# A change to a kernel

A Trainium2 kernel in raw Bass. Each change is traced through the code before it is run; then its result is given, and at the end why.

## The inputs

From the reference program:

~~~python
kernel_name = 'mk_xattn_ffn_d2_seqx_r8_9327f2'
~~~

The reference program's inputs, by name, type and shape:

~~~text
x: float32 [128, 64, 128]
ctx_1024: float32 [128, 64, 128]
L0_xattn_Wq: float32 [128, 128]
L0_xattn_bq: float32 [128]
L0_xattn_Wo: float32 [128, 128]
L0_xattn_bo: float32 [128]
L0_ffn_centroids: float32 [64, 128]
L0_ffn_expert_biases: float32 [64]
L0_ffn_Ws_up: float32 [128, 64]
L0_ffn_Ws_down: float32 [64, 128]
L0_ffn_W_up: float32 [64, 128, 64]
L0_ffn_W_down: float32 [64, 64, 128]
L1_xattn_Wq: float32 [128, 128]
L1_xattn_bq: float32 [128]
L1_xattn_Wk: float32 [128, 128]
L1_xattn_bk: float32 [128]
L1_xattn_Wv: float32 [128, 128]
L1_xattn_bv: float32 [128]
L1_xattn_Wo: float32 [128, 128]
L1_xattn_bo: float32 [128]
L1_ffn_weight: float32 [128, 128]
L1_ffn_ln_gamma: float32 [128]
L1_ffn_ln_beta: float32 [128]
~~~

## The kernel

This version passes the check below. Parts that the changes do not touch are left out, as marked.

~~~python
from contextlib import ExitStack
import numpy as np
import concourse.bass as bass
from concourse import mybir
F32 = mybir.dt.float32
F32R = mybir.dt.float32r
BF16 = mybir.dt.bfloat16
F16 = mybir.dt.float16
I32 = mybir.dt.int32
ALU = mybir.AluOpType
ACT = mybir.ActivationFunctionType
AX = mybir.AxisListType
P = 128
S = 64
D = 128
TILES = 64
H = 16
HD = D // H
# ... lines 19 to 24 left out
BIG = 1e10
SENTINEL = 3.0e38
def at_least(eng, sem, value):
    if isinstance(value, int) and value <= 0:
        return
    eng.wait_ge(sem, value)
def wait_apart(eng, sem, value, idle):
    at_least(eng, sem, value)
    if not isinstance(value, int):
        eng.sem_inc(idle, 1)
def pipeline(eng, count, lag, unroll, step):
# ... lines 36 to 38 left out
    with eng.Fori(first // unroll, count // unroll) as g:
# ... lines 40 to 43 left out
def live(t, lag, count):
    return not isinstance(t, int) or 0 <= t - lag < count
def in_order(stages, count):
    def step(t, r):
        for stage, lag in stages:
            if live(t, lag, count):
                stage(t - lag, (r - lag) % 4)
    return step
def setup(nc, cst, dram, sem):
    landed = sem("s_landed")
    made = sem("s_made")
    done = sem("s_done")
    bias = sem("s_bias")
    with ExitStack() as mem:
# ... lines 58 to 68 stand in the diff
        loads += [(w1[:, k, :], dram[name]) for k, name in enumerate(("Wq1", "Wk1", "Wv1", "Wo1"))]
# ... lines 70 to 76 stand in the diff
        wabs = mem.enter_context(nc.sbuf_tensor("s_wabs", [P, 1], F32))
        wrec = mem.enter_context(nc.sbuf_tensor("s_wrec", [P, 1], F32))
        pw = mem.enter_context(nc.psum_tensor("s_pw", [P, 4, P], F32))
        w_turned = sem("s_w_turned")
        w_chain = sem("s_w_chain")
        zeroed = sem("s_zeroed")
        spectral_loads = [(cst["fbias"][64 * b:64 * b + 1, k, :], dram[name].unsqueeze(0))
                        for b in range(2) for k, name in ((0, "bq1"), (1, "bk1"), (3, "bv1"))]
        with nc.Block() as block:
            @block.gpsimd
            def _(pool):
                nc.gpsimd.memset(cst["fbias"][:], 0.0).then_inc(zeroed, 1)
            @block.sync
            def _(sp):
                with nc.allow_non_contiguous_dma("biases by column, 128 words each"):
                    for dst, src in loads:
                        sp.dma_start(dst, src).then_inc(landed, 16)
                    sp.wait_ge(zeroed, 1)
                    for dst, src in spectral_loads:
                        sp.dma_start(dst, src).then_inc(landed, 16)
            @block.vector
            def _(dve):
                nc.vector.memset(cst["mhalf"][:], -0.5)
                nc.vector.memset(cst["ones"][:], 1.0)
                nc.vector.memset(onerow[:], 1.0).then_inc(made, 1)
# ... lines 102 to 109 stand in the diff
                nc.vector.tensor_scalar(cst["fbias"][:], cst["fbias"][:], float(S), None, ALU.mult)
                dve.wait_ge(w_turned, 1)
                nc.vector.tensor_copy(cst["w1T"][:], pw[:]).then_inc(done, 1)
                nc.vector.tensor_reduce(wabs[:], wt_raw[:], AX.X, ALU.add, apply_absolute_value=True).then_inc(w_chain, 1)
                dve.wait_ge(w_turned, 2)
                nc.vector.tensor_scalar(cst["beta"][:], pbias[:, 256:257], 1.0 / (D * D), None, ALU.mult).then_inc(w_chain, 1)
                dve.wait_ge(w_chain, 2)
                nc.vector.tensor_scalar(wrec[:], cst["beta"][:], 1e-5, None, ALU.add).then_inc(w_chain, 1)
                dve.wait_ge(w_chain, 3)
                nc.vector.reciprocal(wabs[:], wrec[:]).then_inc(w_chain, 1)
                dve.wait_ge(w_chain, 4)
                nc.vector.tensor_scalar(cst["wt"][:], wt_raw[:], wabs[:], 1.5 * 2 ** 23, ALU.mult, ALU.add).then_inc(w_chain, 1)
                dve.wait_ge(w_chain, 5)
                nc.vector.tensor_scalar(cst["wt"][:], cst["wt"][:], 1.5 * 2 ** 23, 1.0, ALU.subtract, ALU.min).then_inc(w_chain, 1)
# ... lines 124 to 127 left out
            def _(pe):
                pe.wait_ge(made, 2)
                pe.wait_ge(landed, 16 * (len(loads) + len(spectral_loads)))
                nc.tensor.transpose(pbias[:, P:P + E], cent[:], cst["ident"][0:E, 0:E])
                nc.tensor.matmul(pbias[:, 0:P], bqB[:], cst["Wo"][:], start=True, stop=False)
                nc.tensor.matmul(pbias[:, 0:P], onerow[:], borow[:], start=False, stop=True).then_inc(bias, 1)
                for k in range(4):
                    ins = nc.tensor.transpose(pw[:, k, :], w1[:, k, :], cst["ident"][:])
# ... lines 136 to 138 left out
                nc.tensor.matmul(pbias[:, 256:257], cst["ones"][:], wabs[:], start=True, stop=True).then_inc(w_turned, 1)
def attention(nc, cst, dram, x, ctxT, x_res, sem, n_tiles=TILES):
    peeled = 16
    pieces = n_tiles // 4 - peeled // 4
    piece = PAIRS * P // pieces
    with ExitStack() as mem:
        def sb(name, shape, dt=F32):
            return mem.enter_context(nc.sbuf_tensor(name, shape, dt))
        def psum(name, shape, dt=F32):
            return mem.enter_context(nc.psum_tensor(name, shape, dt))
        st = sb("a_stats", [P, 2, 6])
        mv = sb("a_mv", [P, 2, 2])
        ve = sb("a_ve", [P, 2, 1])
# ... lines 152 to 160 stand in the diff
        pT = sb("pT", [P, 2, 8, P])
        mx = sb("mx", [P, 2, H])
        rden = sb("rden", [P, 2, H])
        o = sb("o", [P, 2, H, HD])
        oT = sb("oT", [P, 2, P])
        pt_in = psum("pt_in", [P, 4, P])
        pj = psum("pj", [P, 4, P])
        ps = psum("ps", [P, H, S])
        ppT = psum("ppT", [P, 8, P])
        po = psum("po", [P, 512])[:, 0:144].rearrange("p (h d) -> p h d", d=9)
        pb = psum("pb", [P, 4, P])
        loaded = [sem(f"a_loaded{r}") for r in range(4)]
        stats = sem("a_stats_done")
        mean_var = sem("a_mean_var")
        rstd_done = sem("a_rstd_done")
        normed = sem("a_normed")
        biased = sem("a_biased")
        turned = sem("a_turned")
# ... lines 179 to 185 stand in the diff
        exped = sem("a_exped")
        p_turned = sem("a_p_turned")
        p_out = sem("a_p_out")
        weighed = sem("a_weighed")
        recip = sem("a_recip")
        scaled = sem("a_scaled")
        o_turned = sem("a_o_turned")
        o_out = sem("a_o_out")
        wo_done = sem("a_wo_done")
        added = sem("a_added")
        preset = sem("a_preset")
        raw_padded = sem("a_raw_padded")
# ... lines 198 to 208 stand in the diff
                def step(t, r):
                    if not live(t, 0, n_tiles):
                        return
                    wait_apart(sp, projected, t - 3, idle["sp"])
                    wait_apart(sp, stats, 2 * (t - 3), idle["sp"])
                    sp.dma_start(x_res[:, bass.ds(t, 1), :], x[bass.ds(t, 1)].rearrange("a p d -> p a d")).then_inc(loaded[r], 16)
                    sp.dma_start(xcT[:, r, 1, :], ctxT[:, bass.ds(t * P, P)]).then_inc(loaded[r], 16)
                    if isinstance(t, int) and t in weight_loads:
                        at_least(sp, raw_padded, 1)
                        for dst, src in weight_loads[t]:
                            sp.dma_start(dst, src).then_inc(raw_landed, 16)
                weight_loads = {
                    5: [(raw[:, 0, 0:E // 2 * P].rearrange("p (e f) -> p e f", f=FH), dram["W_up"].rearrange("e d f -> d e f"))],
                    8: [(raw[64 * k:64 * k + 64, 1, 0:E // 2 * P].rearrange("f (j d) -> f j d", d=D),
                         dram["W_down"].rearrange("(j k) f d -> k f j d", k=2)[k]) for k in range(2)],
                    9: [(raw[:, 0, E // 2 * P:E // 2 * P + FH], dram["Ws_up"]), (raw[0:FH, 1, E // 2 * P:], dram["Ws_down"])],
                }
                pipeline(sp, n_tiles, peeled, 4, step)
                sp.wait_ge(raw_landed, 16 * 5)
            @block.vector
            def _(dve):
# ... lines 230 to 234 left out
                    wait_apart(dve, stats, 2 * t + 1, idle["dve"])
                    nc.vector.bn_aggr(mv[:, r % 2, :], st[:, r % 2, :]).then_inc(stats, 1)
                def norm(t, r):
                    at_least(dve, rstd_done, 2 * t + 2)
                    at_least(dve, turned, t - 1)
                    nc.vector.tensor_scalar(xn[:, r % 2, :], x_res[:, bass.ds(t, 1), :], mv[:, r % 2, 0:1],
                                            rstd[:, r % 2, :], ALU.subtract, ALU.mult).then_inc(normed, 1)
                def row_max(t, r):
                    at_least(dve, scored, t + 1)
                    nc.vector.tensor_reduce(mx[:, r % 2, :], ps[:], AX.X, ALU.max).then_inc(maxed, 1)
                def shift(t, r):
                    at_least(dve, maxed, t + 1)
                    at_least(dve, p_turned, t - 1)
# ... lines 248 to 254 stand in the diff
                def scale_out(t, r):
                    at_least(dve, recip, t + 1)
                    at_least(dve, o_turned, t - 1)
                    nc.vector.tensor_tensor(o[:, r % 2], po[:, :, 0:8], rden[:, r % 2, :].unsqueeze(2).to_broadcast([P, H, HD]),
                                            ALU.mult).then_inc(scaled, 1)
                def add_out(t, r):
                    at_least(dve, wo_done, t + 1)
                    at_least(dve, biased, t + 1)
                    nc.vector.tensor_tensor(x_res[:, bass.ds(t, 1), :], x_res[:, bass.ds(t, 1), :], pb[:, 1:2, :],
                                            ALU.add).then_inc(added, 1)
                order = ((add_out, 7), (stats_of, 0), (invert_sum, 6), (aggregate, 0), (scale_out, 6), (expand_keys, 2),
                         (row_max, 3), (norm, 0), (shift, 3))
                pipeline(dve, n_tiles, peeled, 4, in_order(order, n_tiles))
# ... lines 268 to 287 stand in the diff
                        nc.gpsimd.tensor_scalar(ve[:, r % 2, :], mv[:, r % 2, 1:2], 1e-5, None, ALU.add).then_inc(rstd_done, 1)
                        at_least(pool, rstd_done, 2 * t + 1)
                        nc.gpsimd.tensor_tensor(rstd[:, r % 2, :], ve[:, r % 2, :], cst["mhalf"][:], ALU.pow).then_inc(rstd_done, 1)
                    if live(t, 1, n_tiles):
                        at_least(pool, normed, t)
                        nc.gpsimd.tensor_tensor(x_res[:, bass.ds(t - 1, 1), :], x_res[:, bass.ds(t - 1, 1), :],
                                                cst["boe"][:].unsqueeze(1), ALU.add).then_inc(biased, 1)
                    if not isinstance(t, int) and r % 2 == 1:
                        low_part(t - r, r // 2)
# ... lines 297 to 303 stand in the diff
                    nc.scalar.copy(pT[:, r % 2], ppT[:]).then_inc(p_out, 1)
                def turned_copy(t, r):
                    at_least(act, turned, t + 1)
                    at_least(act, projected, t - 3)
                    nc.scalar.copy(xcT[:, r % 4, 0, :], pt_in[:, 0, :]).then_inc(turned_out, 1)
                def o_copy(t, r):
                    at_least(act, o_turned, t + 1)
                    at_least(act, wo_done, t - 1)
                    nc.scalar.copy(oT[:, r % 2], pb[:, 0, :]).then_inc(o_out, 1)
# ... lines 313 to 331 stand in the diff
                    nc.scalar.activation(prob[:, r % 2], prob[:, r % 2], ACT.Exp).then_inc(exped, 1)
                act.sem_inc(high, peeled // 2)
                def high_part(t, k):
                    if isinstance(t, int) or k % 2:
                        return
                    if k == 0:
                        at_least(act, raw_landed, 16 * 5)
                    cols = bass.ds(((t - k) // 4 - peeled // 4) * piece, piece)
                    nc.scalar.copy(cst[("wuh", "wdh")[k // 2]][:, cols], raw[:, k // 2, cols]).then_inc(high, 1)
                order = ((exponent, 4), (turned_copy, 1), (o_copy, 6), (probs_out, 4), (split, 1), (high_part, 0))
                pipeline(act, n_tiles, peeled, 4, in_order(order, n_tiles))
            @block.tensor
            def _(pe):
# ... lines 345 to 356 stand in the diff
                    at_least(pe, p_out, t)
                    for j in range(8):
                        ins = nc.tensor.transpose(ppT[:, j, :], prob[:, r % 2, 2 * j:2 * j + 2].rearrange("p a k -> p (a k)"),
                                                  cst["ident"][:])
                    ins.then_inc(p_turned, 1)
                def turn_in(t, r):
                    at_least(pe, normed, t + 1)
                    at_least(pe, turned_out, t)
                    nc.tensor.transpose(pt_in[:, 0, :], xn[:, r % 2, :], cst["ident"][:]).then_inc(turned, 1)
                def turn_o(t, r):
                    at_least(pe, scaled, t + 1)
                    at_least(pe, added, t)
                    nc.tensor.transpose(pb[:, 0, :], o[:, r % 2].rearrange("p h d -> p (h d)"), cst["ident"][:]).then_inc(o_turned, 1)
                def project(t, r):
# ... lines 371 to 380 stand in the diff
                    at_least(pe, scaled, t)
                    for j in range(8):
                        for b in range(2):
                            q = slice(64 * b, 64 * b + 64)
                            ins = nc.tensor.matmul(po[q, 2 * j:2 * j + 2, :], pT[:, r % 2, j, q], vx[:, r % 4, j, b], start=True, stop=True)
                    ins.then_inc(weighed, 1)
                def out_project(t, r):
                    at_least(pe, o_out, t + 1)
                    nc.tensor.matmul(pb[:, 1, :], oT[:, r % 2], cst["Wo"][:], start=True, stop=True).then_inc(wo_done, 1)
                order = ((scores, 3), (turn_in, 1), (weigh, 5), (turn_o, 6), (turn_probs, 4), (project, 1), (out_project, 6))
                pipeline(pe, n_tiles, peeled, 4, in_order(order, n_tiles))
def experts(nc, cst, dram, x_res, y_mean, y_rstd, sem, chunks=TILES // 4):
    turns = chunks * PAIRS
    with ExitStack() as mem:
        def sb(name, shape, dt=F32):
            return mem.enter_context(nc.sbuf_tensor(name, shape, dt))
        def psum(name, shape, dt=F32):
            return mem.enter_context(nc.psum_tensor(name, shape, dt))
        sel = sb("e_sel", [P, (PAIRS - 1) * P], F16)
# ... lines 400 to 413 left out
        xc = sb("r_xc", [P, 4, D])
        xn = sb("r_xn", [P, 4, D])
# ... lines 416 to 431 left out
        cwp = sb("r_cwp", [P, 4, 2, E], F16)
        cwT = sb("r_cwT", [P, 2, 512], F16)
        pu = [psum(f"e_pu{i}", [P, 512]) for i in range(3)]
        pg = [psum(f"e_pg{i}", [P, 512]) for i in range(2)]
        py = [psum(f"e_py{i}", [P, 512]) for i in range(2)]
        pt = psum("e_pt", [P, 4, P])
        pt_aff = pt[:, 0:2, :].rearrange("p a (b e) -> p (a b) e", e=E)
        pt_gates = pt[:, 0:2, :].rearrange("p a b -> p (a b)").bitcast(F16).rearrange("p (t e) -> p t e", t=4)
# ... lines 440 to 476 left out
        def drive(eng, step):
# ... lines 478 to 480 left out
            with eng.Fori(1, turns // unroll) as g:
# ... lines 482 to 486 left out
        with nc.Block() as block:
            @block.gpsimd
            def _(pool):
# ... lines 490 to 493 left out
                def y_root(c):
                    after(y_stats, 2 * c - 2)
                    nc.gpsimd.tensor_scalar(y_ve[:], y_mv[:, :, 1:2], 1e-5, None, ALU.add).then_inc(y_eps, 1)
                    nc.gpsimd.tensor_tensor(y_mean[:, bass.ds((c - 2) * 4, 4)], y_mv[:, :, 0], cst["ones"][:, 0:4],
                                            ALU.mult).then_inc(y_rooted, 1)
                    after(y_eps, c - 1)
                    nc.gpsimd.tensor_tensor(y_rstd[:, bass.ds((c - 2) * 4, 4)], y_ve[:, :, 0], cst["mhalf"][:].to_broadcast([P, 4]),
                                            ALU.pow).then_inc(y_rooted, 1)
                def route(c):
# ... lines 503 to 505 left out
                    nc.gpsimd.tensor_tensor(rstd[:], ve[:], cst["mhalf"][:].to_broadcast([P, 4]), ALU.pow).then_inc(rstd_done, 1)
                    nc.gpsimd.tensor_tensor(xc[:], x_res[:, bass.ds(c * 4, 4), :], mv[:, :, 0:1].to_broadcast([P, 4, D]),
# ... lines 508 to 510 left out
                    nc.gpsimd.tensor_tensor(xn[:], xc[:], rstd[:].unsqueeze(2).to_broadcast([P, 4, D]), ALU.mult).then_inc(normed, 1)
# ... lines 512 to 514 left out
                    nc.gpsimd.tensor_tensor(biased[:], aff[:], cst["eb"][:].unsqueeze(1).to_broadcast([P, 4, E]), ALU.add).then_inc(biased_done, 1)
                    nc.gpsimd.tensor_scalar(uv[:, 0], th[:], 1.0, None, ALU.add)
                    nc.gpsimd.tensor_scalar(uv[:, 1], th[:], -1.0, 1.0, ALU.mult, ALU.add).then_inc(powers, 1)
                    for k in range(2):
                        after(powers, 3 * c + 1 + k)
                        nc.gpsimd.tensor_tensor(uv[:], uv[:], uv[:], ALU.mult).then_inc(powers, 1)
# ... lines 521 to 523 left out
                    nc.gpsimd.tensor_tensor(w_all[:], uv[:, 0], gate[:], ALU.mult).then_inc(weighed, 1)
                    after(compared, c + 1)
                    after(weighed, 2 * c + 1)
                    nc.gpsimd.tensor_tensor(w_top[:], w_all[:], chosen[:], ALU.mult).then_inc(weighed, 1)
                    after(normaliser, c + 1)
                    nc.gpsimd.tensor_tensor(cw[:], w_top[:], wrec[:].unsqueeze(2).to_broadcast([P, 4, E]), ALU.mult).then_inc(gates, 1)
# ... lines 530 to 539 left out
            def _(sp):
                sp.dma_start(sel[:], dram["sel"]).then_inc(landed, 16)
            @block.vector
            def _(dve):
# ... lines 544 to 607 left out
                def step(n, r, chunk):
# ... lines 609 to 612 left out
                    if live(n, 0, turns):
# ... lines 614 to 616 left out
                        if pair < PAIRS - 1:
                            at_least(dve, gate_done, chunk(0) * (PAIRS - 1) + pair + 1)
                            ins = nc.vector.tensor_tensor(m[:, r % 3, :], s[:, r % 3, :], pg[r % 2][:], ALU.mult)
                        else:
                            ins = nc.vector.tensor_scalar(m[:, r % 3, :], s[:, r % 3, :], 1.0, None, ALU.mult)
                        ins.then_inc(gated, 1)
                    if live(n, 1, turns):
# ... lines 624 to 627 left out
                    if live(n, 0, turns) and r % PAIRS in route:
                        route[r % PAIRS](chunk(0) + 1, (r // PAIRS + 1) % 2)
                    if live(n, 8, turns) and (r - 8) % PAIRS == PAIRS - 1:
# ... lines 631 to 638 left out
            def _(act):
                def turned_copy(c, b):
                    at_least(act, turned, c + 1)
                    nc.scalar.copy(xs[:], pt[:])
                def high_part(c, b):
                    at_least(act, up_done, (c - 1) * PAIRS)
                    nc.scalar.copy(xh[:, b, :], pt[:].rearrange("p j t -> p (j t)")).then_inc(turned_out, 1)
                def affinities(c, b):
                    at_least(act, affine, c + 1)
                    nc.scalar.copy(aff[:], pt_aff)
                    nc.scalar.activation(th[:], pt_aff, ACT.Tanh, scale=0.125).then_inc(aff_out, 1)
                def gates_copy(c, b):
                    at_least(act, g_turned, c + 1)
                    nc.scalar.copy(cwT[:, b, :], pt_gates.rearrange("p t e -> p (t e)")).then_inc(g_out, 1)
                route = {10: turned_copy, 11: high_part, 13: affinities, 31: gates_copy}
                def step(n, r, chunk):
# ... lines 655 to 657 left out
                    if live(n, 0, turns):
# ... lines 659 to 661 left out
                    if live(n, 1, turns):
                        at_least(act, gated, n)
                        at_least(act, down_done, n - 3)
                        nc.scalar.copy(mh[:, (r - 1) % 3, :], m[:, (r - 1) % 3, :]).then_inc(m_high, 1)
                    if live(n, 0, turns) and r % PAIRS in route:
                        route[r % PAIRS](chunk(0) + 1, (r // PAIRS + 1) % 2)
                    if live(n, 4, turns) and (r - 4) % PAIRS == PAIRS - 1:
# ... lines 669 to 671 left out
                        nc.scalar.copy(yT[:], py[((r - 4) // PAIRS) % 2][:]).then_inc(y_out, 1)
                drive(act, step)
            @block.tensor
            def _(pe):
                pe.wait_ge(landed, 16)
                def turn_in(c, b):
                    at_least(pe, normed, c + 1)
                    at_least(pe, y_added, c - 1)
                    for j in range(4):
                        ins = nc.tensor.transpose(pt[:, j, :], xn[:, j, :], cst["ident"][:])
# ... lines 682 to 687 left out
                def turn_gates(c, b):
                    at_least(pe, gates, 3 * c + 3)
                    at_least(pe, aff_out, c + 1)
                    for j in range(4):
                        ins = nc.tensor.transpose(pt_gates[:, j, :], cwp[:, j].rearrange("p a e -> p (a e)"), cst["ident16"][:])
                    ins.then_inc(g_turned, 1)
                route = {9: turn_in, 12: affinities, 31: turn_gates}
                def step(n, r, chunk):
# ... lines 696 to 699 left out
                    w = slice(pair * P, pair * P + P)
                    if live(n, 0, turns):
# ... lines 702 to 712 left out
                    if live(n, 3, turns):
                        pd = (r - 3) % PAIRS
                        w = slice(pd * P, pd * P + P)
# ... lines 716 to 723 left out
                    if live(n, 6, turns) and (r - 6) % PAIRS == PAIRS - 1:
# ... lines 725 to 727 left out
                        for j in range(4):
                            ins = nc.tensor.transpose(pt[:, j, :], yT[:, j * P:(j + 1) * P], cst["ident"][:])
                        ins.then_inc(y_turned, 1)
                    if live(n, 0, turns) and r % PAIRS in route:
                        route[r % PAIRS](chunk(0) + 1, (r // PAIRS + 1) % 2)
                drive(pe, step)
def dft_tables():
    f = np.concatenate([np.arange(S // 2 + 1), np.arange(1, S // 2)])
    second = np.arange(S) > S // 2
    angle = 2 * np.pi * np.outer(f, np.arange(S)) / S
    cos, sin = np.cos(angle), np.sin(angle)
    weight = np.where((f == 0) | (f == S // 2), 1.0, 2.0)[:, None] / S
    sign = np.where(second, -1.0, 1.0)[:, None]
    both = lambda m: np.kron(np.eye(2), m)
    return {
        "dft": np.concatenate([both(np.where(second[:, None], -sin, cos).T), both(np.where(second[:, None], cos, -sin).T)], 1),
        "idft_corr": np.concatenate([both(weight * cos), both(weight * sign * sin)], 1) / HD,
        "idft_conv": np.concatenate([both(weight * sign * cos), both(-weight * sin)], 1),
    }
def spectrum(nc, cst, ctx, x_res, y_mean, y_rstd, vf, sums, sem, n_tiles=TILES):
    with ExitStack() as mem:
        def sb(name, shape, dt=F32):
            return mem.enter_context(nc.sbuf_tensor(name, shape, dt))
        def psum(name, shape, dt=F32):
            return mem.enter_context(nc.psum_tensor(name, shape, dt))
        cin = sb("c_cin", [P, 4, D])
        xn = sb("c_xn", [P, 2, D])
        xf = sb("c_xf", [P, 2, 3, P])
        qf = sb("c_qf", [P, 2, 3, D])
        pp = sb("c_pp", [P, 2, 2, D])
# ... lines 758 to 768 left out
        with nc.Block() as block:
            @block.sync
            def _(sp):
# ... lines 772 to 774 left out
                pipeline(sp, n_tiles, 8, 4, in_order(((load, 0),), n_tiles))
            @block.vector
            def _(dve):
                def norm(t, k):
                    at_least(dve, transformed, t - 1)
                    nc.vector.tensor_scalar(xn[:, k % 2, :], x_res[:, bass.ds(t, 1), :], y_mean[:, bass.ds(t, 1)],
                                            y_rstd[:, bass.ds(t, 1)], ALU.subtract, ALU.mult).then_inc(normed, 1)
                def bias(t, k):
# ... lines 783 to 787 left out
                def head_sum(t, k):
                    wait_apart(dve, products, t + 1, idle["dve"])
                    nc.vector.tensor_reduce(sums[:, :, bass.ds(t, 1), :].rearrange("p j a h -> p j (a h)"),
                                            pp[:, k % 2].rearrange("p j (h d) -> p j h d", d=HD), AX.X, ALU.add).then_inc(summed, 1)
                order = ((norm, 1), (head_sum, 6), (bias, 4))
                pipeline(dve, n_tiles, 12, 4, in_order(order, n_tiles))
            @block.gpsimd
            def _(pool):
                def multiply(t, k):
                    at_least(pool, q_out, t + 1)
                    at_least(pool, summed, t - 1)
                    nc.gpsimd.tensor_tensor(pp[:, k % 2], qf[:, k % 2, 0, :].unsqueeze(1).to_broadcast([P, 2, D]), qf[:, k % 2, 1:3, :],
                                            ALU.mult).then_inc(products, 1)
                def residual_bias(t, k):
                    wait_apart(pool, normed, t + 1, idle["pool"])
                    nc.gpsimd.tensor_tensor(x_res[:, bass.ds(t, 1), :], x_res[:, bass.ds(t, 1), :], cst["bo1"][:].unsqueeze(1), ALU.add)
                pipeline(pool, n_tiles, 12, 4, in_order(((multiply, 4), (residual_bias, 3)), n_tiles))
            @block.scalar
            def _(act):
                def spectra_out(t, k):
                    at_least(act, transformed, t + 1)
                    at_least(act, projected, t - 1)
                    nc.scalar.copy(xf[:, k % 2], pf[k % 2][:, 0:3, :]).then_inc(f_out, 1)
                pipeline(act, n_tiles, 12, 4, in_order(((spectra_out, 2),), n_tiles))
            @block.tensor
            def _(pe):
# ... lines 814 to 825 left out
                pipeline(pe, n_tiles, 12, 4, in_order(((project, 4), (transform, 2)), n_tiles))
def delays(nc, cst, sums, cf, sem):
    G = TILES // 8
    with ExitStack() as mem:
        def sb(name, shape, dt=F32):
            return mem.enter_context(nc.sbuf_tensor(name, shape, dt))
        ext = sb("d_ext", [P, 2 * G, S + TOP - DELAYS])
        rep = sb("d_rep", [P, 2 * G, S + TOP - DELAYS])
        m8 = sb("d_m8", [P, 2 * G, TOP])
        e = sb("d_e", [P, 2 * G, S])
        w = sb("d_w", [P, 2 * G, S])
        wsum = sb("d_wsum", [P, 2 * G])
        cT = sb("d_cT", [P, G, P])
        pc = mem.enter_context(nc.psum_tensor("d_pc", [P, G, P], F32))
        pa = mem.enter_context(nc.psum_tensor("d_pa", [P, G, P], F32))
        pb = mem.enter_context(nc.psum_tensor("d_pb", [P, G, P], F32))
# ... lines 842 to 849 left out
        with nc.Block() as block:
            @block.tensor
            def _(pe):
# ... lines 853 to 858 left out
                for g in range(G):
                    ins = nc.tensor.transpose(pc[:, g, :], w[:, 2 * g:2 * g + 2, :].rearrange("p b d -> p (b d)"), cst["ident"][:])
# ... lines 861 to 868 left out
            def _(dve):
                nc.vector.memset(ext[:, :, S:], SENTINEL).then_inc(chain, 1)
                dve.wait_ge(inverted, 1)
                nc.vector.tensor_copy(ext[:, :, 0:S], pc[:].rearrange("p g (b d) -> p (g b) d", b=2)).then_inc(chain, 1)
# ... lines 873 to 877 left out
                nc.vector.tensor_tensor(e[:], ext[:, :, 0:S], m8[:, :, TOP - DELAYS:TOP - DELAYS + 1].to_broadcast([P, 2 * G, S]),
# ... lines 879 to 884 left out
                nc.vector.tensor_tensor(w[:], rep[:, :, 0:S], ext[:, :, 0:S], ALU.not_equal).then_inc(chain, 1)
                dve.wait_ge(chain, 5)
                dve.wait_ge(exped, 1)
                nc.vector.tensor_tensor(w[:], w[:], e[:], ALU.mult).then_inc(chain, 1)
# ... lines 889 to 893 left out
                nc.vector.tensor_tensor(w[:], w[:], wsum[:].unsqueeze(2).to_broadcast([P, 2 * G, S]), ALU.mult).then_inc(weights, 1)
            @block.scalar
            def _(act):
# ... lines 897 to 899 left out
                nc.scalar.copy(cT[:], pc[:]).then_inc(w_out, 1)
                for k, src in enumerate((pa, pb)):
                    act.wait_ge(transformed, k + 1)
                    nc.scalar.copy(cf[:, k].rearrange("p t h -> p (t h)"), src[:].rearrange("p g c -> p (g c)"))
def mix(nc, cst, x_res, vf, cf, xnT, amax, sem):
    W = 2
    groups = TILES // W
    with ExitStack() as mem:
        def sb(name, shape, dt=F32):
            return mem.enter_context(nc.sbuf_tensor(name, shape, dt))
        rr = sb("m_rr", [P, 2, 2, W, D])
# ... lines 911 to 915 left out
        xn = sb("m_xn", [P, 2, W, D])
        po = [mem.enter_context(nc.psum_tensor(f"m_po{i}", [P, 4, P], F32)) for i in range(2)]
        py = [mem.enter_context(nc.psum_tensor(f"m_py{i}", [P, 4, P], F32)) for i in range(2)]
        pt = [mem.enter_context(nc.psum_tensor(f"m_pt{i}", [P, 4, P], F32)) for i in range(2)]
# ... lines 920 to 930 left out
        with nc.Block() as block:
            def product(eng, g, k, j):
                return eng.tensor_tensor(
                    rr[:, k % 2, j].rearrange("p t (h d) -> p (t h) d", d=HD),
                    vf[:, bass.ds(g * W, W), :].rearrange("p t (h d) -> p (t h) d", d=HD),
                    cf[:, j, bass.ds(g * W, W), :].rearrange("p t h -> p (t h)").unsqueeze(2).to_broadcast([P, W * H, HD]), ALU.mult)
            @block.gpsimd
            def _(pool):
# ... lines 939 to 941 left out
                def inverse_root(g, k):
# ... lines 943 to 946 left out
                    nc.gpsimd.tensor_tensor(rstd[:, k % 2, :], ve[:, k % 2, :], cst["mhalf"][:].to_broadcast([P, W]),
# ... lines 948 to 950 left out
            def _(dve):
# ... lines 952 to 969 left out
                def norm(g, k):
                    at_least(dve, rstd_done, 2 * g + 2)
                    at_least(dve, turned, g - 1)
                    for j in range(W):
                        ins = nc.vector.tensor_scalar(xn[:, k % 2, j, :], x_res[:, bass.ds(g * W + j, 1), :], mv[:, k % 2, j, 0:1],
                                                      rstd[:, k % 2, j:j + 1], ALU.subtract, ALU.mult)
# ... lines 976 to 983 left out
            def _(act):
                def o_copy(g, k):
                    at_least(act, inverted, g + 1)
                    at_least(act, projected, g - 1)
                    nc.scalar.copy(oT[:, k % 2], po[k % 2][:, 0:W, :]).then_inc(o_out, 1)
                def affine(g, k):
                    wait_apart(act, turned, g + 1, idle["act"])
                    nc.scalar.activation(xnT[:, bass.ds(g * W * P, W * P)], pt[k % 2][:, 0:W, :], ACT.Identity,
                                         bias=cst["ln_beta"][:], scale=cst["ln_gamma"][:]).then_inc(t_out, 1)
                pipeline(act, groups, 8, 2, in_order(((o_copy, 1), (affine, 5)), groups))
            @block.tensor
            def _(pe):
# ... lines 996 to 1010 left out
                def turn(g, k):
                    at_least(pe, normed, g + 1)
                    at_least(pe, t_out, g - 1)
                    for j in range(W):
                        ins = nc.tensor.transpose(pt[k % 2][:, j, :], xn[:, k % 2, j, :], cst["ident"][:])
                    ins.then_inc(turned, 1)
                pipeline(pe, groups, 8, 2, in_order(((project, 2), (turn, 5), (invert, 1)), groups))
def ternary(nc, cst, x_res, xnT, amax, out, sem, chunks=TILES // 4):
    with ExitStack() as mem:
        def sb(name, shape, dt=F32):
            return mem.enter_context(nc.sbuf_tensor(name, shape, dt))
# ... lines 1022 to 1025 left out
        res = sb("t_res", [P, 2, 4, D])
        pg = mem.enter_context(nc.psum_tensor("t_pg", [P, 512], F32))
        py = [mem.enter_context(nc.psum_tensor(f"t_py{i}", [P, 4, P], F32)) for i in range(2)]
# ... lines 1029 to 1035 left out
        with nc.Block() as block:
            @block.vector
            def _(dve):
# ... lines 1039 to 1042 left out
                edge = float(np.float32(QB - 1e-5)) / QB
                nc.vector.tensor_scalar(bound[:, 0:1], pg[:, P:P + 1], edge, None, ALU.mult)
                nc.vector.tensor_scalar(bound[:, 1:2], pg[:, P:P + 1], -edge, None, ALU.mult).then_inc(chain, 1)
                dve.wait_ge(chain, 3)
                def step(c, r):
                    if live(c, 0, chunks):
# ... lines 1049 to 1051 left out
                    if live(c, 1, chunks):
                        at_least(dve, multiplied, c)
                        at_least(dve, stored[1 - r], (c - 1) // 2 * 16 if isinstance(c, int) else (c - 1 - (1 - r)) * 8)
                        nc.vector.scalar_tensor_tensor(res[:, 1 - r].rearrange("p j d -> p (j d)"), py[1 - r][:].rearrange("p j d -> p (j d)"),
                                                       cst["beta"][:], x_res[:, bass.ds((c - 1) * 4, 4), :].rearrange("p j d -> p (j d)"),
                                                       ALU.mult, ALU.add).then_inc(summed, 1)
                pipeline(dve, chunks, 3, 2, step)
            @block.tensor
            def _(pe):
                pe.wait_ge(chain, 1)
                nc.tensor.transpose(pg[0:1, 0:P], gcol[:], cst["ident"][:]).then_inc(across, 1)
                pe.wait_ge(chain, 2)
                nc.tensor.matmul(pg[:, P:P + 1], cst["ones"][0:1, :], grow[:], start=True, stop=True).then_inc(across, 1)
                def step(c, r):
                    if live(c, 0, chunks):
# ... lines 1067 to 1070 left out
                        ins.then_inc(multiplied, 1)
                pipeline(pe, chunks, 3, 2, step)
            @block.sync
            def _(sp):
                def step(c, r):
                    if live(c, 1, chunks):
                        wait_apart(sp, summed, c, idle["sp"])
                        sp.dma_start(out[bass.ds((c - 1) * 4, 4)].rearrange("j p d -> p j d"), res[:, 1 - r]).then_inc(stored[1 - r], 16)
                pipeline(sp, chunks, 3, 2, step)
                for q in stored:
                    sp.wait_ge(q, 16 * (chunks // 2))
def host_tables():
    r = np.arange(S)
# ... lines 1084 to 1092 stand in the diff
def two_layers(nc, d, out):
    with ExitStack() as mem:
        def sb(name, shape, dt=F32):
            return mem.enter_context(nc.sbuf_tensor(name, shape, dt))
# ... lines 1097 to 1105 stand in the diff
            "ln_gamma": ([D, 1], F32), "ln_beta": ([D, 1], F32), "beta": ([P, 1], F32), "wt": ([D, D], F32),
        }
        cst = {name: sb(name, shape, dt) for name, (shape, dt) in shapes.items()}
        x_res = sb("x_res", [P, TILES + 4, D])
        tile = "(t p) s d -> t (p s) d"
        x = d["x"].rearrange(tile, p=2)
        ctx = d["ctx"].rearrange(tile, p=2)
        y_mean = sb("y_mean", [P, TILES])
        y_rstd = sb("y_rstd", [P, TILES])
        with ExitStack() as ffn:
            for name in ("wuh", "wul", "wdh", "wdl"):
                cst[name] = ffn.enter_context(nc.sbuf_tensor(name, [P, PAIRS * P], F32R))
            setup(nc, cst, d, sem)
            attention(nc, cst, d, x, d["ctxT"], x_res, sem)
            experts(nc, cst, d, x_res, y_mean, y_rstd, sem)
        xnT2 = sb("xnT2", [P, TILES * P])
        vf = sb("vf", [P, TILES, D])
        sums = sb("sums", [P, 2, TILES, H])
# ... lines 1124 to 1128 left out
        ternary(nc, cst, x_res, xnT2, amax, out.rearrange(tile, p=2), sem)
_NAMES = {
    "x": "x", "ctx": "ctx_1024", "Wq": "L0_xattn_Wq", "bq": "L0_xattn_bq", "Wo": "L0_xattn_Wo", "bo": "L0_xattn_bo",
# ... lines 1132 to 1137 left out
def kernel(**inputs):
# ... lines 1139 to 1142 left out
    for short, name in _NAMES.items():
        a = np.ascontiguousarray(inputs[name])
        arrays[f"in_{name}_dram"] = a
        d[short] = nc.dram_tensor(f"in_{name}_dram", a.shape, mybir.dt.from_np(a.dtype), kind="ExternalInput").ap()
    a = np.ascontiguousarray(np.transpose(inputs["ctx_1024"], (2, 0, 1)).reshape(D, TILES * P))
# ... lines 1148 to 1152 left out
    out = nc.dram_tensor("out_0_dram", (2 * TILES, S, D), F32, kind="ExternalOutput").ap()
# ... lines 1154 to 1156 left out
~~~

## The check

Each version is built for the chip and then run in the instruction-level simulator with its race detector on. The run must end, and the outputs must be finite and agree with the reference within bounds. A version can fail by a data race, a semaphore race, a deadlock, NaN or inf, wrong values, a read of memory that it has not written, or a refusal by the build. The simulator fills memory that was never written with NaN and refuses most reads of bytes that still belong to an earlier tile. The race detector takes semaphore waits and drains, with what follows from them, as order. Queue order serves between TensorE's matmuls and transposes, except in the row-tile case below; on another engine it does not order a compute instruction's write after an earlier compute instruction's read, whatever the distance. It also counts as data races, when nothing orders them, two engines on one PSUM bank and 32-partition quadrant, reads included; two matmuls from different row tiles of one tiling mode into one bank and quadrant; and two Pool instructions in which different Q7 cores both read or both write the same 16 partitions, the cores being counted from each operand's start partition. A wait on an engine's compute instruction covers its earlier compute instructions. Most reads of SBUF or PSUM bytes last written under another tensor's name are refused, padding included.

## Change 1, to the kernel above

~~~diff
--- before.py
+++ after.py
@@ -58,11 +58,9 @@
         bqB = mem.enter_context(nc.sbuf_tensor("s_bqB", [P, P], F32))
         borow = mem.enter_context(nc.sbuf_tensor("s_borow", [1, P], F32))
         onerow = mem.enter_context(nc.sbuf_tensor("s_onerow", [1, P], F32))
-        bqc = mem.enter_context(nc.sbuf_tensor("s_bqc", [P, 1], F32))
         pbias = mem.enter_context(nc.psum_tensor("s_pbias", [P, 512], F32))
         loads = [(cst[name][:], dram[name]) for name in ("ident", "ident16", "hmask", "Wq", "Wo")]
-        loads += [(cst["bqH"][64 * b:64 * b + 64, :], dram["bq"].rearrange("(h c) -> c h", h=2)) for b in range(2)]
-        loads += [(bqc[:], dram["bq"].unsqueeze(1)), (borow[:], dram["bo"].unsqueeze(0))]
+        loads += [(cst["bqc"][:], dram["bq"].unsqueeze(1)), (borow[:], dram["bo"].unsqueeze(0))]
         cent = mem.enter_context(nc.sbuf_tensor("s_cent", [E, D], F32))
         loads += [(cent[:], dram["centroids"]), (cst["eb"][:], dram["eb"].unsqueeze(0).to_broadcast([P, E]))]
         w1 = mem.enter_context(nc.sbuf_tensor("s_w1", [P, 4, P], F32))
@@ -70,7 +68,7 @@
         loads += [(cst[name][:], dram[name]) for name in ("dft", "idft_corr", "idft_conv")]
         loads += [(cst["bo1"][:], dram["bo1"].unsqueeze(0).to_broadcast([P, D]))]
         loads += [(cst[name][:], dram[name].unsqueeze(1)) for name in ("ln_gamma", "ln_beta")]
-        mask_raw = mem.enter_context(nc.sbuf_tensor("s_mask", [S, P + 512], F32))
+        mask_raw = mem.enter_context(nc.sbuf_tensor("s_mask", [P, P + 512], F32))
         loads += [(mask_raw[:, 0:P], dram["maskq"]), (mask_raw[:, P:], dram["maskk"])]
         wt_raw = mem.enter_context(nc.sbuf_tensor("s_wt", [P, D], F32))
         loads += [(wt_raw[:], dram["wt"])]
@@ -102,8 +100,8 @@
                 dve.wait_ge(landed, 16 * (len(loads) + len(spectral_loads)))
                 nc.vector.tensor_copy(cst["maskq"][:], mask_raw[:, 0:P])
                 nc.vector.tensor_copy(cst["maskk"][:], mask_raw[:, P:])
-                nc.vector.tensor_scalar(cst["bqs"][:], cst["bqH"][:], float(HD) ** -0.5, None, ALU.mult)
-                nc.vector.tensor_copy(bqB[:], bqc[:].to_broadcast([P, P])).then_inc(made, 1)
+                nc.vector.tensor_scalar(cst["bqs"][:], cst["bqc"][:], float(HD) ** -0.5, None, ALU.mult)
+                nc.vector.tensor_copy(bqB[:], cst["bqc"][:].to_broadcast([P, P])).then_inc(made, 1)
                 dve.wait_ge(bias, 1)
                 nc.vector.tensor_copy(cst["centT"][:], pbias[:, P:P + E]).then_inc(done, 1)
                 nc.vector.tensor_copy(cst["boe"][:], pbias[:, 0:P]).then_inc(done, 1)
@@ -152,9 +150,9 @@
         rstd = sb("a_rstd", [P, 2, 1])
         xn = sb("a_xn", [P, 2, D])
         xcT = sb("xcT", [P, 4, 2, P])
-        qb = sb("qb", [P, 2, 2, 2, S])
-        kraw = sb("kraw", [P, 2, 2, S])
-        kx = sb("kx", [P, 2, 2, 8, S])
+        qT = sb("qT", [P, 2, 2, S])
+        kT = sb("kT", [P, 2, 2, S])
+        kx = sb("kx", [P, 2, 2, 4, S])
         vx = sb("vx", [P, 4, 8, 2, 2, 9])
         prob = sb("prob", [P, 2, H, S])
         raw = sb("raw", [P, 2, PAIRS * P])
@@ -179,7 +177,7 @@
         turned_out = sem("a_turned_out")
         projected = sem("a_projected")
         split_out = sem("a_split_out")
-        keys = [sem(f"a_keys{h}") for h in range(2)]
+        keys = sem("a_keys")
         scored = sem("a_scored")
         maxed = sem("a_maxed")
         shifted = sem("a_shifted")
@@ -198,11 +196,6 @@
         raw_landed = sem("a_raw_landed")
         high = sem("a_high")
         idle = {e: sem(f"a_idle_{e}") for e in ("dve", "sp", "pool")}
-        def expand(eng, ops, t, r, h):
-            at_least(eng, split_out, t + 1)
-            at_least(eng, scored, t - 1)
-            ops.tensor_tensor(kx[:, r % 2, h], kraw[:, r % 2, h, :].unsqueeze(1).to_broadcast([P, 8, S]),
-                              cst["hmask"][:].unsqueeze(2).to_broadcast([P, 8, S]), ALU.mult).then_inc(keys[h], 1)
         with nc.Block() as block:
             @block.sync
             def _(sp):
@@ -248,7 +241,11 @@
                     nc.vector.tensor_tensor(prob[:, r % 2], ps[:], mx[:, r % 2, :].unsqueeze(2).to_broadcast([P, H, S]),
                                             ALU.subtract).then_inc(shifted, 1)
                 def expand_keys(t, r):
-                    expand(dve, nc.vector, t, r, 0)
+                    at_least(dve, split_out, t + 1)
+                    at_least(dve, scored, t - 1)
+                    nc.vector.tensor_tensor(kx[:, r % 2], kT[:, r % 2].unsqueeze(2).to_broadcast([P, 2, 4, S]),
+                                            cst["hmask"][:].unsqueeze(1).unsqueeze(3).to_broadcast([P, 2, 4, S]),
+                                            ALU.mult).then_inc(keys, 1)
                 def invert_sum(t, r):
                     at_least(dve, weighed, t + 1)
                     nc.vector.reciprocal(rden[:, r % 2, :], po[:, :, 8]).then_inc(recip, 1)
@@ -268,20 +265,17 @@
             @block.gpsimd
             def _(pool):
                 nc.gpsimd.memset(raw[:, :, E // 2 * P:], 0.0).then_inc(raw_padded, 1)
-                nc.gpsimd.memset(qb[:], 0.0).then_inc(preset, 1)
                 nc.gpsimd.memset(vx[:], 0.0).then_inc(preset, 1)
-                pool.wait_ge(preset, 2)
+                pool.wait_ge(preset, 1)
                 for d in range(2):
                     nc.gpsimd.memset(vx[64 * d:64 * d + 64, :, :, :, d, 8], 1.0).then_inc(preset, 1)
-                pool.wait_ge(preset, 4)
+                pool.wait_ge(preset, 3)
                 def low_part(t, k):
                     cols = bass.ds((t // 4 - peeled // 4) * piece, piece)
                     wait_apart(pool, high, t // 2 + k + 1, idle["pool"])
                     nc.gpsimd.tensor_tensor(cst[("wul", "wdl")[k]][:, cols], raw[:, k, cols],
                                             cst[("wuh", "wdh")[k]][:, cols].bitcast(F32), ALU.subtract)
                 def step(t, r):
-                    if live(t, 2, n_tiles):
-                        expand(pool, nc.gpsimd, t - 2, (r - 2) % 4, 1)
                     if live(t, 0, n_tiles):
                         at_least(pool, stats, 2 * t + 2)
                         wait_apart(pool, normed, t - 1, idle["pool"])
@@ -297,7 +291,7 @@
                 pipeline(pool, n_tiles, peeled, 4, step)
             @block.scalar
             def _(act):
-                act.wait_ge(preset, 4)
+                act.wait_ge(preset, 3)
                 def probs_out(t, r):
                     at_least(act, p_turned, t + 1)
                     at_least(act, weighed, t - 1)
@@ -313,19 +307,15 @@
                 def split(t, r):
                     at_least(act, projected, t + 1)
                     at_least(act, scored, t - 1)
-                    for q in keys:
-                        at_least(act, q, t - 1)
+                    at_least(act, keys, t - 1)
                     at_least(act, weighed, t - 3)
+                    nc.scalar.activation(qT[:, r % 2].rearrange("p b q -> p (b q)"), pj[:, 0, :], ACT.Identity,
+                                         bias=cst["bqs"][:], scale=float(HD) ** -0.5)
+                    nc.scalar.activation(kT[:, r % 2].rearrange("p b q -> p (b q)"), pj[:, 1, :], ACT.Identity, bias=cst["bqc"][:])
                     for b in range(2):
-                        q = slice(64 * b, 64 * b + 64)
-                        for h in range(2):
-                            nc.scalar.activation(qb[q, r % 2, h, b, :], pj[q, h, 0:64], ACT.Identity,
-                                                 bias=cst["bqs"][q, h:h + 1], scale=float(HD) ** -0.5)
                         for d in range(2):
-                            nc.scalar.copy(vx[64 * d:64 * d + 64, r % 4, :, b, d, 0:8],
-                                           pj[q, 2, :].rearrange("p (a c d) -> p a c d", c=2, d=8)[:, :, d, :])
-                    for h in range(2):
-                        ins = nc.scalar.activation(kraw[:, r % 2, h, :], pj[:, h, 64:128], ACT.Identity, bias=cst["bqH"][:, h:h + 1])
+                            ins = nc.scalar.copy(vx[64 * d:64 * d + 64, r % 4, :, b, d, 0:8],
+                                                 pj[64 * b:64 * b + 64, 2, :].rearrange("p (a c d) -> p a c d", c=2, d=8)[:, :, d, :])
                     ins.then_inc(split_out, 1)
                 def exponent(t, r):
                     at_least(act, shifted, t + 1)
@@ -345,12 +335,18 @@
                 def scores(t, r):
                     at_least(pe, split_out, t + 1)
                     at_least(pe, shifted, t)
-                    for h in range(2):
-                        out = ps[:, 8 * h:8 * h + 8, :]
-                        at_least(pe, keys[h], t + 1)
-                        nc.tensor.matmul(out, cst["maskq"][:], cst["maskk"][:], start=True, stop=False)
-                        ins = nc.tensor.matmul(out, qb[:, r % 2, h].rearrange("p b q -> p (b q)"), kx[:, r % 2, h],
-                                               start=False, stop=True)
+                    at_least(pe, keys, t + 1)
+                    for bank in range(2):
+                        rows = slice(64 * bank, 64 * bank + 64)
+                        nc.tensor.matmul(ps[:, 8 * bank:8 * bank + 8, :], cst["maskq"][rows, :], cst["maskk"][rows, :],
+                                         start=True, stop=False)
+                    for half in range(2):
+                        for b in range(2):
+                            for bank in range(2):
+                                four = 2 * bank + half
+                                rows = slice(32 * four, 32 * four + 32)
+                                ins = nc.tensor.matmul(ps[64 * b:64 * b + 64, 4 * four:4 * four + 4, :], qT[rows, r % 2, b],
+                                                       kx[rows, r % 2, b], start=False, stop=True)
                     ins.then_inc(scored, 1)
                 def turn_probs(t, r):
                     at_least(pe, exped, t + 1)
@@ -371,10 +367,7 @@
                     at_least(pe, turned_out, t + 1)
                     at_least(pe, loaded[r % 4], (t // 4) * 32 + 32 if isinstance(t, int) else (t - r % 4) * 8 + 32)
                     at_least(pe, split_out, t)
-                    for b in range(2):
-                        for h in range(2):
-                            nc.tensor.matmul(pj[64 * b:64 * b + 64, h, :], cst["Wq"][:, 64 * h:64 * h + 64],
-                                             xcT[:, r % 4, :, 64 * b:64 * b + 64], start=True, stop=True)
+                    nc.tensor.matmul(pj[:, 0:2, :], cst["Wq"][:], xcT[:, r % 4], start=True, stop=True)
                     nc.tensor.matmul(pj[:, 2, :], xcT[:, r % 4, 1, :], cst["Wq"][:], start=True, stop=True).then_inc(projected, 1)
                 def weigh(t, r):
                     at_least(pe, p_out, t + 1)
@@ -1084,9 +1077,9 @@
     return {
         "ident": np.eye(P, dtype=np.float32),
         "ident16": np.eye(P, dtype=np.float16),
-        "hmask": np.kron(np.ones((2, 1)), np.kron(np.eye(8), np.ones((HD, 1)))).astype(np.float32),
-        "maskq": np.tile(np.where(r[:, None] > r[None, :], -BIG, 0.0), (1, 2)).astype(np.float32),
-        "maskk": np.tile(np.eye(S), (1, 8)).astype(np.float32),
+        "hmask": np.kron(np.ones((4, 1)), np.kron(np.eye(4), np.ones((HD, 1)))).astype(np.float32),
+        "maskq": np.tile(np.where(r[:, None] > r[None, :], -BIG, 0.0), (2, 2)).astype(np.float32),
+        "maskk": np.tile(np.eye(S), (2, 8)).astype(np.float32),
         "sel": np.kron(np.arange(P)[:, None] % E == np.arange(E)[None, :], np.ones((1, FH))).astype(np.float16),
         **{k: v.astype(np.float32) for k, v in dft_tables().items()},
     }
@@ -1097,9 +1090,9 @@
         def sem(name):
             return mem.enter_context(nc.semaphore(name))
         shapes = {
-            "ident": ([P, P], F32), "ident16": ([P, P], F16), "hmask": ([P, 8], F32), "maskq": ([S, P], BF16),
-            "maskk": ([S, 512], BF16), "ones": ([P, P], F32), "mhalf": ([P, 1], F32),
-            "Wq": ([D, D], F32), "Wo": ([D, D], F32), "bqH": ([P, 2], F32), "bqs": ([P, 2], F32), "boe": ([P, D], F32),
+            "ident": ([P, P], F32), "ident16": ([P, P], F16), "hmask": ([P, 4], F32), "maskq": ([P, P], BF16),
+            "maskk": ([P, 512], BF16), "ones": ([P, P], F32), "mhalf": ([P, 1], F32),
+            "Wq": ([D, D], F32), "Wo": ([D, D], F32), "bqc": ([P, 1], F32), "bqs": ([P, 1], F32), "boe": ([P, D], F32),
             "centT": ([D, E], F32), "eb": ([P, E], F32),
             "w1T": ([D, 4, D], F32), "fbias": ([P, 4, D], F32), "bo1": ([P, D], F32),
             "dft": ([P, 2 * P], F32), "idft_corr": ([P, 2 * P], F32), "idft_conv": ([P, 2 * P], F32),
~~~

### Trace

1. The diff, hunk by hunk.
- setup: `bqc` moves into `cst["bqc"]`, and the two `bqH` loads go. `mask_raw` grows to `[P, 640]`. `bqs` is now `[P, 1]`, made from `bqc`.
- attention buffers: `qb` and `kraw` become `qT` and `kT` `[P,2,2,64]`, and `kx` becomes `[P,2,2,4,64]`.
- `keys` becomes one semaphore and `expand` is removed. The DVE `expand_keys` writes all of `kx[:, r%2]`.
- Pool: the `qb` memset and the expand go, and the `preset` counts change from 2/4 to 1/3. ACT waits for `preset` 3.
- ACT `split`: two full-width activations from `pj[:,0]` and `pj[:,1]`, then four `vx` copies. The last copy increments `split_out`.
- PE `scores`: two K=64 mask matmuls, then eight K=32 matmuls into `ps` banks 0 and 1.
- PE `project`: one N=256 matmul into `pj[:, 0:2, :]`.
- Host tables and `shapes` are resized.

2. Setup counts. Both waits use `16 * (len(loads) + len(spectral_loads))`, so they follow the shorter list. `cst["bqc"]` is written by its DMA before the DVE wait on `landed`. `maskq` is tiled (2,2) to 128×128 and `maskk` (2,8) to 128×512. Both match `mask_raw[:, 0:P]` and `mask_raw[:, P:]`. `hmask` is kron(ones(4,1), 32×4), which is 128×4 and matches `[P, 4]`. Per partition, `qb`+`kraw`+`kx` shrink from 512+256+2048 to 256+256+1024 words, so space falls.

3. `preset`. The `vx` memset gives 1 and the two ones-memsets give 3, so the waits 1 and 3 agree. Does `qT` need the removed zero fill? `split` writes all 128 partitions × 128 columns of `qT[:, r%2]` and of `kT[:, r%2]` before incrementing `split_out`. No unwritten byte is read.

4. Waits lost with the Pool expand: `split_out >= t-1` and `scored >= t-3` in Pool's step t. Pool's remaining work touches `ve`, `mv`, `rstd`, `x_res`, `raw` and the weight parts. Each of these keeps its own wait on `stats`, `normed`, `rstd_done` or `high`. None of them concerns `kx`, `kT` or `ps`.

5. Slot reuse.
- `split(t)` overwrites `qT[t%2]`, last read by `scores(t-2)`. The line `at_least(act, scored, t - 1)` covers it: for t=2, `scored >= 1`.
- `kT[t%2]` was last read by `expand_keys(t-2)`. `keys` rises by 1 per tile, so `keys >= t-1` covers it: for t=63, 62 means tile 61 is done.
- `expand_keys(t)` waits `split_out >= t+1` and `scored >= t-1` before it writes `kx[t%2]`.
- `project(t)` waits `split_out >= t`. That increment sits on the last ACT copy and covers the earlier reads of `pj`.
- `scores(t)` waits `shifted >= t` before it overwrites `ps`.

Is there a cycle? Split runs at lag 1, expand at lag 2 and scores at lag 3. `split(t)` in step t+1 needs `scores(t-2)`, the first stage of PE's step t+1. That stage needs `keys >= t-1` from DVE's step t. The chain points backwards, so there is no deadlock.

6. Values of `project` and the scores. `pj[:,0]` is Wq^T·xn^T and `pj[:,1]` is Wq^T·ctx^T, laid out [feature, token]. The output is 256 fp32 inside one bank. The bias is per feature partition, so `[P,1]` fits. Partition p holds head p//8. `hmask[p, j]` is 1 where (p%32)//8 = j. With rows 32·four to 32·four+31, column group j yields head 4·four+j, written at `ps[.., 4*four + j, :]`. The arithmetic is right. The DVE output has three free dims [2,4,64] in SBUF, and both inputs start at partition 0.

7. Written-bits. `ps` is 16×64 fp32 = 4 KiB, two banks. Heads 0-7 lie in bank 0 and heads 8-15 in bank 1. Each mask matmul with `start=True` writes 128 partitions × 512 columns, clearing its bank's bits and setting them again. Each later `start=False` matmul adds once onto its 64 partitions × 256 columns. The accumulation is sound.

8. Row tiles in `scores`. The Trainium skill, TensorE: Matmul & The Clock Gate, takes the tile row from the operands' start partition in SBUF. The mask matmuls use rows 0-63 into bank 0 and rows 64-127 into bank 1. These are different row tiles but different banks, so they do not clash with each other. The eight K=32, M=64 matmuls run in this order:

| # | half | b | bank | four | row start | output quadrants |
|---|---|---|---|---|---|---|
| 1 | 0 | 0 | 0 | 0 | 0 | 0,1 |
| 2 | 0 | 0 | 1 | 2 | 64 | 0,1 |
| 3 | 0 | 1 | 0 | 0 | 0 | 2,3 |
| 4 | 0 | 1 | 1 | 2 | 64 | 2,3 |
| 5 | 1 | 0 | 0 | 1 | 32 | 0,1 |
| 6 | 1 | 0 | 1 | 3 | 96 | 0,1 |
| 7 | 1 | 1 | 0 | 1 | 32 | 2,3 |
| 8 | 1 | 1 | 1 | 3 | 96 | 2,3 |

Do two row tiles write one bank and quadrant? Matmul 1 writes `ps[0:64, 0:4, :]` from row tile 0. Matmul 5 writes `ps[0:64, 4:8, :]` from row tile 32. Both are in bank 0, quadrants 0 and 1, and both use the same 32-row by 64-column tiling mode. The pairs 3/7, 2/6 and 4/8 are alike.

9. Does anything order matmul 1 before matmul 5? The three `at_least` lines of `scores` all stand before the mask matmuls. Inside the `half` loop there is no wait and no drain. The only increment is `ins.then_inc(scored, 1)` on matmul 8. Only queue order separates the pair, with three matmuls between them. The check grants queue order between TensorE instructions except across row tiles, and it names this case as a data race. The columns differ, 0-255 against 256-511, but the rule goes by bank and quadrant. The Trainium skill, PSUM — Partial Sum Buffer, says that different row tiles may not access one bank at the same time and that software must synchronise them. It records a collision error for two such writes into one bank and quadrant. Putting `bank` innermost spaces the pair apart but adds no semaphore between them.

10. When is this met? `scores(0)` runs in PE's step 3, in the peeled part, after `split_out >= 1` and `keys >= 1`. Steps 2 to 5 show those counts are reached. The pair occurs on the first tile on every schedule.

11. Build legality. `qT` and `kx` rows start together at 0, 32, 64 and 96, and the outputs start at 0 or 64. These are the tile positions the TensorE text allows. It mentions a hardware bug for quadrant 3 only in connection with column groups. Whether the builder has a further check on a start at partition 96 is not in the printed lines.

12. Weighing. The counts, shapes, first writes and values close. The fault that remains is the unsynchronised pair of K=32 matmuls from row tiles 0 and 32 into bank 0, quadrants 0 and 1 of `ps`, met at tile 0. A build refusal over the row-96 operands would come earlier, but nothing printed shows one. The forecast is a data race reported as a PSUM bank conflict across row tiles.

Verdict before the run: it fails with a data race (chance of passing: 10 in 100).

### Result

The version failed with a data race.

~~~text
PsumBankConflict: PSUM bank conflict (core 0): PE WRITE(ps) and the earlier PE WRITE(ps) both use PSUM bank 2, partitions 0-31, and nothing orders them: the earlier instruction is PE instruction #17 and engine PE is only synchronized with PE instructions through #12. PSUM collision: two Tensor Engine matmuls from different row tiles (stationary operands at SBUF partitions 0 and 32, tiling mode 32x64) write the same PSUM bank quadrant (partitions 0-63 and 0-63) without ordering. The PE array runs different row tiles of one tiling mode concurrently; on trn2 this is NRT error 1004 (PSUM_COLLISION) at 4 or more fp32 columns per matmul and silently wrong sums at 1-2 columns.
Prior Instruction I-1622 :  PE Matmult out=[dt.float32@ps_set:[[1024, 64], [1, 256]]] in=[dt.float32@kx_set:[[1024, 32], [1, 256]], dt.float32@qT_set:[[256, 32], [1, 64]]] start_tensor_calc=False stop_tensor_calc=True tile_size=(32, 64) tile_position=(0, 0) 
Current Instruction I-1626 :  PE Matmult out=[dt.float32@ps_set+256:[[1024, 64], [1, 256]]] in=[dt.float32@kx_set+32768:[[1024, 32], [1, 256]], dt.float32@qT_set+8192:[[256, 32], [1, 64]]] start_tensor_calc=False stop_tensor_calc=True tile_size=(32, 64) tile_position=(32, 0) 
~~~

## Trying a fix

Steps 8 and 9 found this fault. I-1622 is matmul 1, `ps[0:64, 0:4, :]` at tile_position (0, 0). I-1626 is matmul 5, offset 256, at (32, 0). Both share PSUM bank 2. A counted PE wait between the halves also orders 2/6, 3/7 and 4/8.

~~~diff
--- before.py
+++ after.py
@@ -179,4 +179,5 @@
         split_out = sem("a_split_out")
         keys = sem("a_keys")
+        half_scored = sem("a_half_scored")
         scored = sem("a_scored")
         maxed = sem("a_maxed")
@@ -342,4 +343,7 @@
                                          start=True, stop=False)
                     for half in range(2):
+                        if half:
+                            ins.then_inc(half_scored, 1)
+                            at_least(pe, half_scored, t + 1)
                         for b in range(2):
                             for bank in range(2):
~~~

Matmul 4 raises `half_scored` once per tile, and the wait for `t + 1` covers matmuls 1 to 4 before matmul 5 starts. The next tile's increment follows that wait on PE, so no semaphore race or deadlock arises. The semaphore total returns to what it was with two `keys`. Masks and first-half matmuls already passed in order. The remaining risk is a hidden fault in later tiles or a numeric difference, which weighs little. Chance of passing: 88 in 100.

The patched version stopped with an error in the simulator.

~~~text
RuntimeError: I-1627: start=False matmul into ps outside an open accumulation group in that PSUM bank (none started, already stopped, or the data belongs to another group): missing start=True?
~~~

### A second try, on top of the first

The first try's cause was right, but its patch fell short: the PSUM conflict is gone, and a group fault that it hid now shows. Each mask matmul opens a whole bank of `ps` with `start=True, stop=False`. Matmuls 1 to 4, half 0, then carry `stop=True` and close both banks, first quadrants 0 and 1, then 2 and 3. Matmul 5 is `start=False` into bank 0, quadrants 0 and 1, which matmul 1 has closed. I-1627 is likely matmul 5, one past I-1626 because of the new wait. The change set this off by its eight matmuls ending in `start=False, stop=True)`. Every bank and quadrant receives two of them, so only the second, in half 1, may stop. A new `start=True` would discard the mask.

~~~diff
--- before.py
+++ after.py
@@ -351,5 +351,5 @@
                                 rows = slice(32 * four, 32 * four + 32)
                                 ins = nc.tensor.matmul(ps[64 * b:64 * b + 64, 4 * four:4 * four + 4, :], qT[rows, r % 2, b],
-                                                       kx[rows, r % 2, b], start=False, stop=True)
+                                                       kx[rows, r % 2, b], start=False, stop=half == 1)
                     ins.then_inc(scored, 1)
                 def turn_probs(t, r):
~~~

Matmuls 1 to 4 leave their groups open, and 5 to 8 each close one bank over two quadrants, so all are closed before `scored` rises. Arithmetic, waits and semaphore totals stay as they were. The risk is that the stop may be followed by column, leaving columns 0-255 of each bank pending when DVE reads. The refusal of a matmul at offset 256 after a stop on columns 0-255 speaks for whole banks. Chance of passing: 85 in 100.

The patched version passed the check.

The run confirms the wait and the later stop together. The wait alone was refused; the later stop alone was not run. The patched version was not run on a chip. The patch cures the row-tile fault: the wait after matmul 4 orders all four pairs. It also orders second-half matmuls after first-half matmuls into the other bank, which the rule does not ask for. Within a half, the matmuls into the two banks, which come from different row tiles, stay unordered. The later stop corrects only the group marking that the simulator follows. That I-1627 is matmul 5 stays a guess from the numbering. Nothing else in `scores` needs mending.

## Why change 1 failed

The deciding rule is in the message, and the Trainium skill, PSUM — Partial Sum Buffer, agrees: different row tiles of one tiling mode may not write one bank and quadrant unless software orders them, because they run concurrently. Before the change, each bank got one mask matmul and one scores matmul, both with operands starting at partition 0.

The second fault has its own rule in the simulator: once a `stop=True` matmul has closed a bank's group in the quadrants it writes, a later `start=False` matmul there, written with the same arguments as those of `scores`, is refused, other columns included, until a matmul with `start=True, stop=False` opens a group there again, as the mask matmuls do for each tile. The old `scores` kept to it, because one matmul per bank opened the group and one closed it.

By the message and that page, a chip would raise error 1004 at 256 columns per matmul; not run on a chip. The same page says that the last-matmul flag has no observable effect on trn2, so the early stop is a fault of the program's group marking and not a cause of wrong sums there.

The trace in hindsight. Steps 8 and 9 decided the first failure, and they hold. Step 7 fell short: it judged the accumulation sound by `start` alone and did not follow `stop=True`, which two matmuls carry in every bank and quadrant. Step 12 therefore named the row-tile pair as the only fault left, while a second one lay behind it. The trace's "bank 0" is the first bank of `ps`, which the message calls PSUM bank 2. The offsets `qT_set+8192` (32×256) and `kx_set+32768` (32×1024) give slot 0 and b=0, so likely tile 0. The step numbering in steps 5 and 10 rested on the left-out body of `pipeline`. The doubt of step 11 is settled: the build accepted the operands at partition 96. The values of step 6 are borne out by the patched version, which passed.

To carry over. When a matmul is split into row tiles with K below 128, tabulate each matmul's operand start partition against the PSUM bank and quadrant it writes. Two row starts of one tiling mode on one bank and quadrant need a semaphore wait or a drain between them, or outputs in separate banks or quadrants; disjoint columns and spacing in the queue do not order them. Add the `start` and `stop` flags to the same table: only the last matmul of a group in a bank and quadrant may stop it.
